# A change to a kernel

A Trainium2 kernel in raw Bass. Each change is traced through the code before it is run; then its result is given, and at the end why.

## The inputs

The reference program's inputs, by name, type and shape:

~~~text
L0_attn_x: float32 [16, 512, 256]
L0_attn_Wq: float32 [256, 256]
L0_attn_bq: float32 [256]
L0_attn_Wk: float32 [256, 256]
L0_attn_bk: float32 [256]
L0_attn_Wv: float32 [256, 256]
L0_attn_bv: float32 [256]
L0_attn_gamma: float32 [256]
L0_attn_beta: float32 [256]
L0_ffn_router_w: float32 [8, 256]
L0_ffn_experts_bias: float32 [8]
L0_ffn_w1: float32 [8, 256, 512]
L0_ffn_w3: float32 [8, 256, 512]
L0_ffn_w2: float32 [8, 512, 256]
L0_ffn_sw1: float32 [1, 256, 512]
L0_ffn_sw3: float32 [1, 256, 512]
L0_ffn_sw2: float32 [1, 512, 256]
~~~

## The kernel

This version passes the check below. Parts that the changes do not touch are left out, as marked.

~~~python
from contextlib import ExitStack
import concourse.bass as bass
from concourse import mybir
ALU = mybir.AluOpType
ACT = mybir.ActivationFunctionType
AX_X = mybir.AxisListType.X
F32 = mybir.dt.float32
R32 = mybir.dt.float32r
BF16 = mybir.dt.bfloat16
U32 = mybir.dt.uint32
I32 = mybir.dt.int32
P = 128
# ... lines 13 to 18 left out
def routed_chunks(tokens, experts, size):
    return (2 * tokens + experts * (size - 1)) // size
def region_rows(tokens, size):
    return tokens + size
def await_(engine, sem, count):
    if not isinstance(count, int) or count > 0:
        engine.wait_ge(sem, count)
def chain(engine, sem, per_batch):
    at = [0, 0]
    def begin(batch):
        at[:] = [batch, 0]
    def mark(ins):
        at[1] += 1
        ins.then_inc(sem, 1)
    def link(ins):
        mark(ins)
        engine.wait_ge(sem, at[0] * per_batch + at[1])
    def end():
        assert at[1] == per_batch, tuple(at)
    return begin, mark, link, end
def attention_phase(nc, t, part_dram, xn_dram, expert_rows, plan):
    B, S, C = t["x"].shape
    H = 16
    D = C // H
    NT = S // P
    NC = C // P
    HT = H // NC
    E = t["rw"].shape[0]
# ... lines 47 to 52 left out
    GB = 4
    GT = GB * NT
    CHUNKS = routed_chunks(B * S, E, S)
# ... lines 56 to 59 left out
    with ExitStack() as ctx:
# ... lines 61 to 72 left out
        rbias_b = sb("rbias_b", [P, E])
        one = sb("one", [1, 1])
        bcol = sb("bcol", [P, 2 * NC])
        wqk = [sb(f"wqk_{s}", [P, NC, 2 * NC, P], R32) for s in "hl"]
        wv = [sb(f"wv_{s}", [P, NC, C + E], R32) for s in "hl"]
# ... lines 78 to 81 left out
        rw_sb = ln_t[0:E, 0]
        tree1, tree2, tree3 = sb("tree1", [P, NT, 8]), sb("tree2", [P, NT, 4]), sb("tree3", [P, NT, 2])
# ... lines 84 to 102 left out
        logits = sb("logits", [P, B, NT, E])
        xrow = sb("xrow", [P, 2, NT, C])
        pick, scan = sb("pick", [P, 2, GT, E]), sb("scan", [P, GT, E])
        both, bothb = sb("both", [P, GT, E]), sb("bothb", [P, GT + 1, E], BF16)
        first_of = sb("first_of", [P, 2, GT])
        countdown, carry, carry_i = sb("countdown", [P, E]), sb("carry", [P, E]), sb("carry_i", [P, E], I32)
        region, small, small_i = sb("region", [P, E]), sb("small", [P, 3, E]), sb("small_i", [P, E], I32)
        trib, ones = sb("trib", [P, P], BF16), sb("ones", [P, P], BF16)
        chunk_at_i, chunk_at = sb("chunk_at_i", [P, CHUNKS], I32), sb("chunk_at", [P, CHUNKS])
        after = sb("after", [P, CHUNKS, E - 1])
        chunk_f = sb("chunk_f", [P, 2, CHUNKS])
# ... lines 114 to 117 left out
        (w_in, rows_in, consts, consts_dve, w_cut, rw_ps, rw_cut, setup_sem, bcol_ps, bcol_ok, pads, x_in,
         a_ready, sq_done, s1_ready, mk_ready, xt_ps, xh_done, xl_done, xn_stored, cleared,
         qk_ps, qf_ready, r1_done, b1_done, b2_done, v_ps, v_out, vaug_done, mk_ps, mk_out,
         mk_stored, s_scored, s_max, st_scored, exp_done, pv_done, ot_copied, o_ps, o_normed,
         y_stored, chain_ln, chain_small, chain_mask, mean_part, mean_ready, var_part, r0_ready, d1_ready, r1_ready, root_ready,
         rd_ready, mask_part, mask_sum, chain_neg, chain_norm, chain_quot, q_ready, normed,
         both_ready, ranks_ready, ranks_read, routes_ready, table_ready, chain_route, chain_table, filled) = [sem(n) for n in (
# ... lines 125 to 127 left out
             "st_scored exp_done pv_done ot_copied o_ps o_normed y_stored chain_ln chain_small chain_mask mean_part mean_ready var_part r0_ready d1_ready r1_ready root_ready "
# ... lines 129 to 131 left out
        qk_written, aug_loaded, nm_ready, neg_ps, neg_out, neg_stored, neg_loaded, row_in, scattered = (
            [sem(f"{n}{i}") for i in range(2)] for n in (
                "qk_written", "aug_loaded", "nm_ready", "neg_ps", "neg_out", "neg_stored", "neg_loaded", "row_in",
                "scattered"))
# ... lines 136 to 147 left out
        NU = len(s_units)
        NU2 = NU // 2
        assert len(st_units) == NU and NU % 4 == 0
# ... lines 151 to 158 left out
        AT_K = (10, 11, 15, 17)
# ... lines 160 to 168 left out
        AT_V_OUT = (26, 28, 31, 33)
        AT_MEAN, AT_CENTRE, AT_VAR = (1, 2), 4, (13, 14)
        AT_R0, AT_R1, AT_RD, AT_QUOT, AT_BITS = 18, 20, 23, 25, 27
        AT_MASKS = (40, 41, 43)
        K_BANK, V_BANK, O_BANK = (1, 0, 0, 1), (0, 1, 1, 0), (0, 0, 1, 0)
        S0, V1, R0, Q1, T1, D1, R1, SH, SL, REM, T2, T3, ROOT, RD, NRD, DH, DL, SUM, MEAN, MASK_SUM = (
            2, 1, 0, 3, 4, 5, 6, 7, 8, 9, 10, 11, 12, 13, 14, 15, 16, 17, 18, 19)
        TILE_ORDER = [t_ + NC * w for t_ in range(NC) for w in range(2)]
        AT_BEST = (4, 6, 9, 10, 12, 16)
        AT_RANK = 36
        AT_SLOT = (38, 39)
        AT_BEST_LAST = (2, 3, 4, 5, 6, 7)
        AT_RANK_LAST = 10
        AT_SLOT_LAST = (12, 13)
        AT_TABLE = (15, 17, 19)
# ... lines 184 to 192 stand in the diff
            def static(i):
                body(i, i % 2, 1 <= i <= B, 0 <= i < B, 0 <= i + 1 < B, 0 <= i + 2 < B, 0 <= i + 3 < B)
            for i in range(-3, B + 1):
                static(i)
        block = ctx.enter_context(nc.Block())
        @block.sync
        def _(sp):
            end_reg = ctx.enter_context(sp.register("end"))
            wst = qf[:].rearrange("p a (c n) -> p a c n", c=NC)
            sp.dma_start(wst[:, 0], t["wq"].rearrange("(c p) n -> p c n", p=P)).then_inc(w_in, 16)
            sp.dma_start(wst[:, 1], t["wk"].rearrange("(c p) n -> p c n", p=P)).then_inc(w_in, 16)
            sp.dma_start(wst[:, 2], t["wv"].rearrange("(c p) n -> p c n", p=P)).then_inc(w_in, 16)
            def load_x(b):
                sp.dma_start(x_sb[:], t["x"][b].rearrange("(t p) c -> p t c", p=P)).then_inc(x_in, 16)
            load_x(0)
            for dst, src in ((bv_b, t["bv"]), (rbias_b, t["rb"])):
                sp.dma_start(dst[:], src.rearrange("(a n) -> a n", a=1).to_broadcast([P, src.shape[0]])
                             ).then_inc(rows_in, 16)
            sp.dma_start(rw_sb[:], t["rw"]).then_inc(rows_in, 16)
            sp.dma_start(brow[:, 0:C], t["bq"].rearrange("(a n) -> a n", a=1)).then_inc(rows_in, 16)
            sp.dma_start(brow[:, C:2 * C], t["bk"].rearrange("(a n) -> a n", a=1)).then_inc(rows_in, 16)
            def store_norm(b):
                await_(sp, mk_ready, b + 1)
                sp.dma_start(xn_dram[b].rearrange("(t p) c -> p t c", p=P), xn[:]).then_inc(xn_stored, 16)
            def fetch(b):
# ... lines 218 to 228 stand in the diff
                                 ).then_inc(filled, 16)
            def store_parts(b, tt):
                if tt == 0:
                    for k in range(2):
                        await_(sp, aug_loaded[k], 16 * AUG_DMAS * b)
                for w in range(2):
                    await_(sp, b2_done, 2 * NC * b + 2 * tt + w + 1)
                    sp.dma_start(part_scr[w, :, tt].rearrange("a r n -> r a n"),
                                 parts[:, :, tt + NC * w, :]).then_inc(qk_written[tt], 16)
            def store_masks(b):
                await_(sp, mk_out, b + 1)
                sp.dma_start(mask_scr.rearrange("w (t p) -> (w t) p", p=P), mkT[:]).then_inc(mk_stored, 16)
            def load_aug(b, par, tt):
                heads = slice(HH * tt, HH * (tt + 1))
                for n, (qp, kp) in enumerate(PART_PAIRS):
# ... lines 244 to 251 left out
            def load_neg(b, par, tt):
# ... lines 253 to 255 left out
                sp.dma_start(q_aug[par][ROWS_S:ROWS_ST, HH * tt:HH * (tt + 1)].rearrange("a h n -> a (h n)"),
                             neg_scr[tt].rearrange("(a h) n -> a (h n)", a=2)).then_inc(neg_loaded[tt], 16)
            await_(sp, pads, 2)
            def body(i, par, tail, attend, maxima, project, norm):
                if maxima:
                    await_(sp, st_scored, NU * i)
# ... lines 262 to 264 left out
                    load_neg(i, par, 1)
                if project:
                    store_norm(i + 2)
                if norm and (not isinstance(i, int) or i + 4 < B):
                    await_(sp, a_ready, i + 4)
                    load_x(i + 4)
                if project:
                    store_parts(i + 2, 0)
                    await_(sp, qk_written[0], 16 * 2 * (i + 3))
                    store_masks(i + 2)
                if tail:
                    await_(sp, o_normed, GROUPS * i)
                    sp.dma_start(part_dram[i - 1].rearrange("(t p) c -> p t c", p=P), y[:]).then_inc(y_stored, 16)
                if project:
                    if attend:
# ... lines 280 to 294 stand in the diff
        @block.gpsimd
        def _(pool):
            gp = nc.gpsimd
            gp.memset(identf[:], 1.0).then_inc(consts, 1)
            gp.memset(cmaskf[:], 0.0).then_inc(consts, 1)
            gp.memset(half[:], 0.5).then_inc(consts, 1)
            gp.memset(one[:], 1.0).then_inc(consts, 1)
            for k, value in enumerate((1.0 / C, LN1_EPS, -1.0)):
                gp.memset(norm_consts[:, k], value).then_inc(consts, 1)
            await_(pool, consts, 7)
            gp.affine_select(out=identf[:], in_=identf[:], compare_op=ALU.is_equal, fill=0.0, base=0,
                             pattern=[[-1, P]], channel_multiplier=1).then_inc(consts, 1)
            gp.affine_select(out=cmaskf[:, 0], in_=cmaskf[:, 0], compare_op=ALU.is_ge, fill=MASKED, base=0,
                             pattern=[[-1, P]], channel_multiplier=1).then_inc(consts, 1)
            gp.affine_select(out=cmaskf[:, 1], in_=cmaskf[:, 1], compare_op=ALU.is_ge, fill=MASKED, base=0,
                             pattern=[[1, P]], channel_multiplier=-1).then_inc(consts, 1)
            gp.iota(chunk_at_i[:], pattern=[[S, CHUNKS]], base=0, channel_multiplier=0).then_inc(consts, 1)
# ... lines 312 to 319 left out
            def scatter(b, tiles):
                await_(pool, routes_ready, b // GB + 1)
                await_(pool, row_in[b % 2], 16 * (b // 2 + 1))
                for n in tiles:
                    for k in range(2):
                        at = plan["slot"][:, k, NT * b + n:NT * b + n + 1]
                        gp.indirect_dma_start(expert_rows, bass.IndirectOffsetOnAxis(ap=at, axis=0), xrow[:, b % 2, n],
                                              None).then_inc(scattered[b % 2], 16)
# ... lines 328 to 338 left out
            def fold4(a, b, final):
                small_op(gp.tensor_tensor(tree2[:], a, b, ALU.add))
                t2 = tree2[:].rearrange("p t (a b) -> p t a b", b=2)
                small_op(gp.tensor_tensor(tree3[:], t2[:, :, :, 0], t2[:, :, :, 1], ALU.add))
                return gp.tensor_tensor(final, tree3[:, :, 0], tree3[:, :, 1], ALU.add)
            def fold16(final):
                v = lanes[:].rearrange("p t (a b) -> p t a b", b=4)
                t1 = tree1[:].rearrange("p t (a b) -> p t a b", b=4)
                small_mark(gp.tensor_tensor(t1[:, :, 0], v[:, :, 0], v[:, :, 1], ALU.add))
                small_op(gp.tensor_tensor(t1[:, :, 1], v[:, :, 2], v[:, :, 3], ALU.add))
                return fold4(t1[:, :, 0], t1[:, :, 1], final)
            def small_mean(b):
                small_begin(b)
                await_(pool, mean_part, 2 * (b + 1))
                small_op(fold16(s[SUM]))
                await_(pool, a_ready, b)
                gp.tensor_tensor(s[MEAN], s[SUM], inverse, ALU.mult).then_inc(mean_ready, 1)
            def small_variance(b):
# ... lines 357 to 359 left out
                small_op(gp.tensor_tensor(s[V1], s[T1], eps, ALU.add))
                gp.tensor_tensor(s[S0], s[V1], half[:], ALU.pow).then_inc(s1_ready, 1)
            def small_step(b):
                await_(pool, r0_ready, b + 1)
                small_op(gp.tensor_tensor(s[Q1], s[V1], s[R0], ALU.mult))
                small_op(gp.tensor_tensor(s[T1], s[Q1], s[S0], ALU.add))
                gp.tensor_tensor(s[D1], s[T1], half[:], ALU.mult).then_inc(d1_ready, 1)
            def small_root(b):
# ... lines 368 to 372 left out
                small_op(gp.tensor_tensor(s[T1], s[REM], s[REM], ALU.add))
# ... lines 374 to 378 left out
                gp.tensor_tensor(s[ROOT], s[T1], s[D1], ALU.add).then_inc(root_ready, 1)
# ... lines 380 to 390 left out
            def quotient(b):
# ... lines 392 to 397 left out
                await_(pool, b1_done, 2 * NC * b)
                quot(gp.tensor_tensor(ln_t[:], ln_q[:], high_root, ALU.mult))
                quot(gp.tensor_tensor(ln_t[:], ln_t[:], ln_a[:], ALU.subtract))
                quot(gp.tensor_tensor(product, ln_q[:], low_root, ALU.mult))
                quot(gp.tensor_tensor(ln_t[:], ln_t[:], product, ALU.add))
                quot(gp.tensor_tensor(product, ln_t[:], minus_reciprocal, ALU.mult))
                quot_end()
                await_(pool, xn_stored, 16 * b)
                await_(pool, xt_ps, NC * b)
                gp.tensor_tensor(xn[:], ln_q[:], product, ALU.add).then_inc(normed, 1)
            await_(pool, rows_in, 16 * 5)
            def body(i, par, tail, attend, maxima, project, norm):
                mine = scattered_in(i)
                one = mine[0] if len(mine) == 1 else None
                if norm:
# ... lines 413 to 431 stand in the diff
                    small_step(i + 3)
                if project:
                    second(i + 2, 3)
# ... lines 435 to 450 stand in the diff
        def _(act):
            fn = nc.scalar.activation
            def exps(b, u):
                g, j, h, heads = st_units[u]
                w = S - P * j
                await_(act, st_scored, NU * b + u + 1)
                if u == first_unit[g, j]:
                    await_(act, pv_done, NPV * b + NT * g + j - 1)
                fn(pT[:, j % 2, h:h + heads, 0:w], unit_view(st_ps[u % 2], heads, w), ACT.Exp).then_inc(exp_done, 1)
            def copy_out(b, g):
                await_(act, pv_done, NPV * b + NT * (g + 1))
                await_(act, o_ps, GROUPS * b + g - 1)
                fn(oTs[:, g % 2], oT[g % 2][:], ACT.Copy).then_inc(ot_copied, 1)
            def copy_neg(b, tt):
# ... lines 465 to 480 left out
            def body(i, par, tail, attend, maxima, project, norm):
                for s in range(NU):
# ... lines 483 to 495 left out
                    if s in AT_K and project:
                        tile_out(i + 2, AT_K.index(s))
# ... lines 498 to 507 left out
                    if s == AT_SQUARE and norm:
# ... lines 509 to 514 left out
        def _(dve):
# ... lines 516 to 524 left out
            for e in range(E):
                setup_mark(vec.memset(countdown[:, e:e + 1], float(E - e)))
# ... lines 527 to 550 left out
            rwp = misc[0][:, 0:NC * E].rearrange("p (c e) -> p c e", c=NC)
            setup(vec.tensor_copy(wv[0][:, :, C:C + E], rwp))
            vec.tensor_tensor(wv[1][:, :, C:C + E], rwp, wv[0][:, :, C:C + E].bitcast(F32), ALU.subtract
# ... lines 554 to 560 left out
            def row_sums(rows_, h):
                t_ = slice(2 * h, 2 * h + 2)
                return vec.tensor_reduce(lanes[:, t_], rows_[:, t_].rearrange("p t (k l) -> p t l k", l=16), AX_X,
                                         ALU.add)
# ... lines 565 to 575 left out
            def ln_var(b, h):
                if h == 0:
                    await_(dve, sq_done, b + 1)
                t_ = slice(2 * h, 2 * h + 2)
                vec.tensor_reduce(lanes[:, t_, 0:8], ln_t[:, t_].rearrange("p t (w k) -> p t w k", k=C // 8), AX_X,
                                  ALU.add).then_inc(var_part, 1)
# ... lines 582 to 626 left out
            def values_out(b, q):
# ... lines 628 to 631 left out
                vec.tensor_tensor(vtmp[:, q], bank[:, 0:C], bv_b[:], ALU.add)
                vec.tensor_tensor(logits[:, b, q], bank[:, C:C + E], rbias_b[:], ALU.add).then_inc(v_out, 1)
            def row_maximum(b, u):
                q, h, heads, keys = s_units[u]
                await_(dve, s_scored, NU * b + u + 1)
                vec.tensor_reduce(mx[:, q, h:h + heads], unit_view(s_ps[u % 2], heads, keys), AX_X, ALU.max
                                  ).then_inc(s_max, 2)
            def minus_maxima(b, tt):
                m = mx[:, :, HH * tt:HH * (tt + 1)]
                await_(dve, s_max, 2 * NU * b + 2 * NU2 * (tt + 1))
# ... lines 642 to 645 left out
            def normalise(b, g):
# ... lines 647 to 649 left out
                vec.tensor_tensor(rsum[:], om[:, :, :, D], mq[:, b].rearrange("p (t o) -> p t o", o=1).to_broadcast(
                    [P, NT, GH]), ALU.add).then_inc(chain_norm, 1)
# ... lines 652 to 658 left out
            wide = [P, GT, E]
# ... lines 660 to 663 left out
            def group_scores(g, a):
                if a:
                    return both[:]
                return logits[:, GB * g:GB * (g + 1)].rearrange("p b t e -> p (b t) e")
            def best_value(g, a):
                if a == 0:
                    route_begin(g)
                    await_(dve, v_out, NT * GB * (g + 1))
# ... lines 672 to 677 left out
            def first_pick(g):
                route(vec.tensor_tensor(pick[:, 0], across(countdown[:]), each(first_of[:, 0]), ALU.is_equal))
                route(vec.scalar_tensor_tensor(both[:], pick[:, 0], LOWEST, group_scores(g, 0), ALU.mult, ALU.add))
            def second_pick(g):
                route(vec.tensor_tensor(pick[:, 1], across(countdown[:]), each(first_of[:, 1]), ALU.is_equal))
                vec.tensor_tensor(bothb[:, 0:GT], pick[:, 0], pick[:, 1], ALU.add).then_inc(both_ready, 1)
            def group_ranks(g):
                await_(dve, ranks_ready, g + 1)
                counts = misc[0][:, 0:(GT + 1) * E].rearrange("p (t e) -> p t e", e=E)
                route(vec.tensor_tensor(both[:], counts[:, 0:GT], across(carry[:]), ALU.add))
                vec.tensor_tensor(carry[:], counts[:, GT], carry[:], ALU.add).then_inc(ranks_read, 1)
                await_(dve, ranks_read, g + 1)
            def group_slots(g):
                for a in range(2):
                    route(vec.tensor_tensor(scan[:], pick[:, a], both[:], ALU.mult))
                    route(vec.tensor_reduce(plan["slot_f"][:, a, GT * g:GT * (g + 1)], scan[:], AX_X, ALU.add))
# ... lines 694 to 715 left out
            def table_sizes():
                table_mark(vec.tensor_copy(carry_i[:], carry[:]))
                table(vec.tensor_scalar(small[:, 0], carry[:], float(S - 1), None, ALU.add))
# ... lines 719 to 723 left out
                table_mark(vec.tensor_scalar(gaps, sizes, -1.0, float(STRIDE), ALU.mult, ALU.add))
                table(vec.tensor_copy(small[:, 0], sizes))
            def table_ends():
                cur, reach = 0, 1
                while reach < E:
                    table_mark(vec.tensor_copy(small[:, 1 - cur, 0:reach], small[:, cur, 0:reach]))
                    table(vec.tensor_tensor(small[:, 1 - cur, reach:], small[:, cur, reach:],
                                            small[:, cur, 0:E - reach], ALU.add))
                    cur, reach = 1 - cur, 2 * reach
                assert cur == 1
            def table_chunks():
                shape = [P, CHUNKS, E - 1]
                ends, skips = (r[:, 0:E - 1].rearrange("p (o e) -> p o e", o=1).to_broadcast(shape)
                               for r in (small[:, 1], gaps))
                at = chunk_at[:].rearrange("p (r o) -> p r o", o=1).to_broadcast(shape)
                table(vec.tensor_tensor(after[:], at, ends, ALU.is_ge))
                table(vec.tensor_reduce(chunk_f[:, 0], after[:], AX_X, ALU.add))
                table(vec.tensor_tensor(after[:], after[:], skips, ALU.mult))
                table(vec.tensor_reduce(chunk_f[:, 1], after[:], AX_X, ALU.add))
                table(vec.tensor_tensor(chunk_f[:, 1], chunk_f[:, 1], chunk_at[:], ALU.add))
                table(vec.tensor_scalar(chunk_f[:, 1], chunk_f[:, 1], carry[:, E - 1:E], None, ALU.min))
                vec.tensor_copy(plan["expert"][:], chunk_f[:, 0])
                vec.tensor_copy(plan["row"][:], chunk_f[:, 1]).then_inc(table_ready, 1)
            def body(i, par, tail, attend, maxima, project, norm):
                for s in range(NU):
# ... lines 749 to 762 left out
                    if maxima and s in (NU2 - 1, NU - 1):
                        minus_maxima(i + 1, s // NU2)
                    if group_at(i) is not None:
# ... lines 766 to 784 left out
                    if norm:
# ... lines 786 to 809 left out
        def _(pe):
# ... lines 811 to 813 left out
            for c in range(NC):
                last = tp(misc[0][:, E * c:E * (c + 1)], rw_sb[:, P * c:P * (c + 1)], identf[0:E, 0:E])
            last.then_inc(rw_ps, 1)
            await_(pe, w_cut, 2)
            for u in range(2 * NC):
                last = mm(misc[1][:, u:u + 1], browp[0:1, P * u:P * (u + 1)], one[:], start=True, stop=True)
# ... lines 820 to 836 left out
            def values(b, q):
                for c in range(NC):
                    last = three(misc[V_BANK[q]][:, 0:C + E], [xhl[:, a, c, P * q:P * (q + 1)] for a in range(2)],
# ... lines 840 to 844 left out
            def row_scores(b, par, u):
                if u % NU2 == 0:
                    await_(pe, aug_loaded[u // NU2], 16 * AUG_DMAS * (b + 1))
                await_(pe, s_max, 2 * NU * b + 2 * (u - 1))
# ... lines 849 to 861 left out
            def column_scores(b, par, u):
                if u % NU2 == 0:
                    await_(pe, neg_loaded[u // NU2], 16 * (b + 1))
                await_(pe, exp_done, NU * b + u - 1)
# ... lines 866 to 872 left out
                last.then_inc(st_scored, 1)
            def weigh(b, par, g, j):
                if (g, j) == (0, 0):
                    await_(pe, vaug_done, b + 1)
                await_(pe, exp_done, NU * b + last_unit[g, j] + 1)
# ... lines 878 to 889 left out
            def ranks(g):
                await_(pe, both_ready, g + 1)
                width = (GT + 1) * E
                picks = bothb[:].rearrange("p t e -> p (t e)")
                mm(misc[0][:, 0:width], trib[:], picks, start=True, stop=False, skip_group_check=True)
                for n in range(1, GT + 1):
                    last = mm(misc[0][:, E * n:width], ones[:], picks[:, 0:width - E * n], start=False, stop=n == GT,
                              skip_group_check=True)
                last.then_inc(ranks_ready, 1)
            def body(i, par, tail, attend, maxima, project, norm):
                for s in range(NU):
# ... lines 901 to 907 left out
                    if s == AT_ROWS[3] and tail:
                        await_(pe, v_out, NT * (min(i + 2, B) if isinstance(i, int) else i + 2))
                        await_(pe, o_normed, GROUPS * i - 2)
                        if group_at(i - 1) is not None:
                            await_(pe, ranks_read, group_at(i - 1) + 1)
                        output_rows(i - 1, 3)
                    if project:
# ... lines 915 to 922 left out
                        if s == AT_K[0]:
                            await_(pe, xl_done, NC * (b + 1))
                            project_tile(b, 0)
                        if s == AT_K[1]:
# ... lines 927 to 930 left out
                        if s == AT_K[2]:
                            await_(pe, qf_ready, 2 * NC * b + 2)
                            project_tile(b, 2)
                        if s == AT_K[3]:
                            await_(pe, mk_out, b + 1)
                            project_tile(b, 3)
                    if s == AT_ROWS[0] and attend:
# ... lines 938 to 940 left out
                        if group_at(i) is not None and not project:
# ... lines 942 to 977 left out
                    if group_at(i) is not None and project and s == AT_RANK:
# ... lines 979 to 981 left out
                    if group_at(i) is not None and not project and s == AT_RANK_LAST:
# ... lines 983 to 995 left out
def ffn_phase(nc, t, part_dram, xn_dram, expert_rows, plan, out):
    B, S, C = t["x"].shape
    E, _, HID = t["w1"].shape
    NT, NC, NH = S // P, C // P, HID // P
    TILES = B * NT
    CHUNKS = routed_chunks(B * S, E, S)
    STEPS = CHUNKS + B
    assert CHUNKS % 2 == 1 and CHUNKS >= 2 * B + 4
    PIECES = 6
    ACC, GOT = 4, 3
    expert_results = nc.dram_tensor("expert_results", (CHUNKS * S, C), F32, kind="Internal").ap()
    with ExitStack() as ctx:
# ... lines 1008 to 1013 left out
        acc = sb("acc", [P, ACC, NT, C])
        got = sb("got", [P, GOT, 2, NT, C])
        w_raw = sb("w_raw", [P, 2, 3, NC * HID])
        w_up = [[sb(f"w_up_{s}{i}", [P, 2, NC, HID], R32) for s in "hl"] for i in range(2)]
        w_dn = [[sb(f"w_dn_{s}{i}", [P, NH, C], R32) for s in "hl"] for i in range(2)]
        xr = sb("xr", [P, NT, C])
        xc = [sb(f"xc{i}", [P, 2, NC, S], R32) for i in range(2)]
        hid = [[sb(f"hid_{s}{i}", [P, NH, S], R32) for s in "hl"] for i in range(2)]
# ... lines 1022 to 1030 left out
        place = sb("place", [P, 2, TILES], U32)
        gu = [ps(f"gu{i}", [P, 2, 512]) for i in range(2)]
        yp = ps("yp", [P, NT, C])
# ... lines 1034 to 1037 left out
        acc_in = [sem(f"acc_in{i}") for i in range(ACC)]
        gathered = [sem(f"gathered{i}") for i in range(GOT)]
        (w_high, w_low, xr_in, xt_ps, xh_done, xl_done, gu_ready, silu_done, h_done, hh_done, hl_done, y_ready, y_out,
         y_stored, stored, gate_chain, exp_ready, consts, final_chain, final_done, params_in, norm_in, res_in,
         sum_ready, res_ready, row_sums, mean_ready, centred, vs_done, out_chain, y_scaled, norm_read,
         norm_stored, placed) = [sem(n) for n in (
             "w_high w_low xr_in xt_ps xh_done xl_done gu_ready silu_done h_done hh_done hl_done y_ready y_out "
             "y_stored stored gate_chain exp_ready consts final_chain final_done params_in norm_in res_in "
             "sum_ready res_ready row_sums mean_ready centred vs_done out_chain y_scaled norm_read "
             "norm_stored placed").split()]
        def known(v):
            return isinstance(v, int)
        def piece(q, par):
# ... lines 1051 to 1053 left out
            m = NH // 2 * (q - 4)
            raw = w_raw[:, par, 2, C * m:C * (m + NH // 2)].rearrange("p (m n) -> p m n", n=C)
            return w_dn[par][0][:, m:m + NH // 2], w_dn[par][1][:, m:m + NH // 2], raw
        def routed(engine, step):
# ... lines 1058 to 1064 left out
            for r in range(2 * B + 2, CHUNKS):
                step(r, r % 2, None, B if r < 2 * B + 4 else None)
        def shared(step):
            for c in range(B):
                step(CHUNKS + c, (CHUNKS + c) % 2, c)
        block = ctx.enter_context(nc.Block())
        @block.sync
        def _(sp):
            expert_reg = ctx.enter_context(sp.register("expert"))
            row_reg = ctx.enter_context(sp.register("row"))
            def load_w(k, par, w1, w3, w2):
                if not known(k) or k >= 2:
                    sp.wait_ge(w_low, (k - 1) * PIECES)
                for a, (w, parts) in enumerate(((w1, NC), (w3, NC), (w2, NH))):
# ... lines 1079 to 1082 left out
            def load_routed(k, par):
                sp.reg_load(expert_reg, plan["expert"][0:1, bass.ds(k, 1)])
                e = sp.snap(expert_reg)
                load_w(k, par, *(t[n].rearrange("e c n -> (e c) n")[bass.ds(e * t[n].shape[1], t[n].shape[1]), :]
                                 for n in ("w1", "w3", "w2")))
            def chunk_rows(r):
                sp.reg_load(row_reg, plan["row"][0:1, bass.ds(r, 1)])
                row = sp.snap(row_reg)
                return expert_rows[bass.ds(row, S), :]
            def load_x(n, src):
                if not known(n) or n:
                    sp.wait_ge(xt_ps, NC * n)
                sp.dma_start(xr[:], src.rearrange("(t p) c -> p t c", p=P)).then_inc(xr_in, 16)
            def load_acc(c):
                sp.wait_ge(norm_stored, 16 * (c + 2))
                if c >= ACC:
                    sp.wait_ge(stored, 16 * (c - ACC + 1))
                sp.dma_start(acc[:, c % ACC], part_dram[c].rearrange("(t p) c -> p t c", p=P)
                             ).then_inc(acc_in[c % ACC], 16)
            def load_norm(pair):
                sp.wait_ge(norm_read, pair)
                for dst, src in ((out_y, part_dram), (out_sum, xn_dram)):
                    sp.dma_start(dst, src[pair - 1].rearrange("(t p) c -> p t c", p=P)).then_inc(norm_in, 16)
            def load_residual(pair):
                sp.dma_start(out_res, t["x"][pair - 1].rearrange("(t p) c -> p t c", p=P)).then_inc(res_in, 16)
            def store_norm(pair):
                sp.wait_ge(norm_read, pair + 1)
                sp.dma_start(part_dram[pair - 1].rearrange("(t p) c -> p t c", p=P), out_whole
                             ).then_inc(norm_stored, 16)
            def store_result(r):
                sp.wait_ge(y_out, r + 1)
                sp.dma_start(expert_results[bass.ds(r * S, S), :].rearrange("(t p) c -> p t c", p=P), yo[:]
                             ).then_inc(y_stored, 16)
# ... lines 1116 to 1121 stand in the diff
                else:
                    load_x(r + 2, chunk_rows(r + 2))
                if not known(r) or r:
                    store_result(r - 1)
                if par == 0 and begins is not None:
                    load_norm(begins)
                if known(r) and r == CHUNKS - 2:
                    load_shared(CHUNKS)
                elif not known(r) or r < CHUNKS - 2:
                    load_routed(r + 2, par)
                if par == 0 and begins is not None:
                    load_residual(begins)
                if par == 1 and ends is not None:
                    store_norm(ends)
            def shared_step(n, par, c):
                if c == 0:
                    store_result(CHUNKS - 1)
                    load_acc(0)
# ... lines 1140 to 1148 stand in the diff
            load_routed(0, 0)
            load_x(1, chunk_rows(1))
            load_routed(1, 1)
            for dst, src in ((gamma_b, t["gamma"]), (beta_b, t["beta"])):
# ... lines 1153 to 1160 stand in the diff
            gp.memset(ident[:], 1.0).then_inc(consts, 1)
            for k, value in enumerate((1.0 / C, LN2_EPS, -0.5, -0.5, 1.5)):
                gp.memset(fixed[:, k], value).then_inc(consts, 1)
            pool.wait_ge(consts, 6)
            gp.affine_select(out=ident[:], in_=ident[:], compare_op=ALU.is_equal, fill=0.0, base=0,
                             pattern=[[-1, P]], channel_multiplier=1).then_inc(consts, 1)
            def cut_low(k, par, pieces=range(PIECES)):
                for q in pieces:
# ... lines 1169 to 1183 stand in the diff
            def norm_beta(pair):
                pool.wait_ge(res_in, 16 * pair)
                gp.tensor_tensor(out_res, out_res, beta_b[:].rearrange("p (o c) -> p o c", o=1).to_broadcast(
                    [P, NT, C]), ALU.add).then_inc(res_ready, 1)
            def norm_root(pair):
                pool.wait_ge(vs_done, pair)
                gp.tensor_tensor(outs[2], vs[:], fixed[:, 0], ALU.mult).then_inc(out_chain, 1)
                pool.wait_ge(out_chain, 8 * pair - 7)
                gp.tensor_tensor(outs[3], outs[2], fixed[:, 1], ALU.add).then_inc(out_chain, 1)
                pool.wait_ge(out_chain, 8 * pair - 6)
                gp.tensor_tensor(outs[4], outs[3], fixed[:, 2], ALU.pow).then_inc(out_chain, 1)
                pool.wait_ge(out_chain, 8 * pair - 5)
                gp.tensor_tensor(outs[5], outs[4], outs[4], ALU.mult).then_inc(out_chain, 1)
                pool.wait_ge(out_chain, 8 * pair - 4)
                gp.tensor_tensor(outs[6], outs[5], outs[3], ALU.mult).then_inc(out_chain, 1)
# ... lines 1199 to 1201 left out
                gp.tensor_tensor(outs[6], outs[5], fixed[:, 4], ALU.add).then_inc(out_chain, 1)
                pool.wait_ge(out_chain, 8 * pair - 1)
                gp.tensor_tensor(outs[8], outs[6], outs[4], ALU.mult).then_inc(out_chain, 1)
            def norm_end(pair):
                pool.wait_ge(y_scaled, pair)
                pool.wait_ge(res_ready, pair)
                pool.wait_ge(norm_stored, 16 * pair)
                gp.tensor_tensor(out_whole, out_y, out_res, ALU.add).then_inc(norm_read, 1)
            def step(r, par, begins, ends):
                if par == 1 and begins is not None:
                    norm_sum(begins)
                cut_low(r + 1, 1 - par, (0, 1))
                if par == 0 and ends is not None:
                    norm_end(ends)
                if par == 1 and begins is not None:
                    norm_beta(begins)
                    norm_root(begins)
                cut_low(r + 1, 1 - par, range(2, PIECES))
            cut_low(0, 0)
            pool.wait_ge(params_in, 32)
# ... lines 1222 to 1229 stand in the diff
            def cut_high(k, half, pieces):
                for q in pieces:
                    high, _, raw = piece(q, half)
                    if q == 0:
                        act.wait_ge(w_in[half], 24 * (k - half) + 48)
                    fn(high, raw, ACT.Copy).then_inc(w_high, 1)
            def tile(n, par, m):
                act.wait_ge(gu_ready, NH * n + m + 1)
                fn(sil[:, m % 2], gu[m % 2][:, 0], ACT.Silu).then_inc(silu_done, 1)
                act.wait_ge(h_done, NH * n + m + 1)
                fn(hid[par][0][:, m], hf[:, m % 2], ACT.Copy).then_inc(hh_done, 1)
            def x_high(n, par):
                for c in range(NC):
                    act.wait_ge(xt_ps, NC * n + c + 1)
                    fn(xc[par][:, 0, c], xt[:, c], ACT.Copy).then_inc(xh_done, 1)
            def routed_step(r, par, begins, ends):
# ... lines 1246 to 1248 left out
                if par == 0 and ends is not None:
                    norm_scale(ends)
                if par == 1 and begins is not None:
                    norm_squares(begins)
                if not known(r) or r:
# ... lines 1254 to 1257 left out
                if not known(r) or r:
                    act.wait_ge(y_ready, r)
                cut_high(r + 1, 1 - par, (4, 5))
                tile(r, par, 3)
            def shared_step(n, par, c):
# ... lines 1263 to 1265 left out
                if c == 0:
                    copy_result(CHUNKS - 1)
                for m in range(1, NH):
# ... lines 1269 to 1277 left out
            def copy_result(r):
                act.wait_ge(y_ready, r + 1)
                if not known(r) or r:
                    act.wait_ge(y_stored, 16 * r)
                fn(yo[:], yp[:], ACT.Copy).then_inc(y_out, 1)
# ... lines 1283 to 1295 left out
        def _(dve):
            vec = nc.vector
            _, _, link, _ = chain(dve, gate_chain, 0)
            def tile(n, par, m):
                if not known(n) or NH * n + m >= 2:
                    dve.wait_ge(hl_done, NH * n + (m - 1))
                dve.wait_ge(silu_done, NH * n + m + 1)
                vec.tensor_tensor(hf[:, m % 2], sil[:, m % 2], gu[m % 2][:, 1], ALU.mult).then_inc(h_done, 1)
                dve.wait_ge(hh_done, NH * n + m + 1)
# ... lines 1305 to 1311 left out
            def add_shared(c):
                dve.wait_ge(y_ready, CHUNKS + c + 1)
                dve.wait_ge(acc_in[c % ACC], 16 * (c // ACC + 1))
                at = acc[:, c % ACC]
                vec.tensor_tensor(at, yp[:], at, ALU.add).then_inc(y_out, 1)
            def norm_centre(pair):
                dve.wait_ge(sum_ready, pair)
                vec.tensor_reduce(outs[0], out_sum, AX_X, ALU.add).then_inc(row_sums, 1)
                dve.wait_ge(mean_ready, pair)
                for i in range(NT):
                    last = vec.scalar_tensor_tensor(out_y[:, i], out_sum[:, i], sm2[:, 1, i:i + 1], gamma_b[:],
                                                    ALU.add, ALU.mult)
                last.then_inc(centred, 1)
            def routed_step(r, par, begins, ends):
                tile(r, par, 0)
                x_low(r + 1, 1 - par)
                if par == 1 and begins is not None:
                    norm_centre(begins)
                for m in range(1, NH):
                    tile(r, par, m)
# ... lines 1332 to 1338 stand in the diff
                    at = acc[:, c % ACC, i]
# ... lines 1340 to 1346 stand in the diff
                    x_low(n + 1, 1 - par)
# ... lines 1348 to 1358 stand in the diff
            link(vec.tensor_scalar(gate[:, 2], gate[:, 1], 1.0, None, ALU.add))
            link(vec.reciprocal(gate[:, 3], gate[:, 2]))
            link(vec.tensor_tensor(gate[:, 4], gate[:, 1], gate[:, 3], ALU.mult))
            x_low(0, 0)
            at = plan["slot_f"][:]
            for e in range(1, E):
                link(vec.tensor_scalar(passed[:], plan["slot_f"][:], float(region_rows(B * S, S) * e),
                                       plan["gaps"][:, e - 1:e], ALU.is_ge, ALU.mult))
                link(vec.tensor_tensor(place_f[:], at, passed[:], ALU.subtract))
                at = place_f[:]
            vec.tensor_copy(place[:], place_f[:]).then_inc(placed, 1)
# ... lines 1370 to 1378 stand in the diff
            PRODUCTS = ((0, 0), (0, 1), (1, 0))
            def transposes(n):
                pe.wait_ge(xr_in, 16 * (n + 1))
                if not known(n) or n:
                    pe.wait_ge(xl_done, NC * n)
                for c in range(NC):
                    for i in range(NT):
                        last = tp(xt[:, c, P * i:P * (i + 1)], xr[:, i, P * c:P * (c + 1)], ident[:])
                    last.then_inc(xt_ps, 1)
            def up(n, m, par, wpar):
                if not known(n) or NH * n + m >= 2:
                    pe.wait_ge(h_done, NH * n + (m - 1))
                for a in range(2):
                    k = 0
                    for c in range(NC):
                        for x, y in PRODUCTS:
                            last = mm(gu[m % 2][:, a], w_up[wpar][x][:, a, c, P * m:P * (m + 1)], xc[par][:, y, c],
                                      start=k == 0, stop=k == 3 * NC - 1)
                            k += 1
                last.then_inc(gu_ready, 1)
            def down(n, par, wpar):
                pe.wait_ge(hl_done, NH * (n + 1))
                if not known(n) or n:
                    pe.wait_ge(y_out, n)
                for i in range(NT):
                    j = 0
                    for m in range(NH):
                        for x, y in PRODUCTS:
# ... lines 1407 to 1412 stand in the diff
                pe.wait_ge(xl_done, NC * (r + 1))
                up(r, 0, par, par)
                transposes(r + 1)
                if not known(r) or r:
                    pe.wait_ge(w_low, PIECES * r)
                    down(r - 1, 1 - par, 1 - par)
                for m in range(1, NH):
                    up(r, m, par, par)
            def shared_step(n, par, c):
                wpar = CHUNKS % 2
                pe.wait_ge(w_low, PIECES * (CHUNKS + 1))
                pe.wait_ge(xl_done, NC * (n + 1))
                up(n, 0, par, wpar)
                if c < B - 1:
                    transposes(n + 1)
                down(n - 1, 1 - par, wpar if c else 1 - wpar)
                for m in range(1, NH):
# ... lines 1430 to 1434 left out
            down(STEPS - 1, (STEPS - 1) % 2, CHUNKS % 2)
def program(nc, t, out):
    B, S, C = t["x"].shape
    E, NT = t["rw"].shape[0], S // P
    part_dram = nc.dram_tensor("attention_sum", (B, S, C), F32, kind="Internal").ap()
    xn_dram = nc.dram_tensor("layernorm_rows", (B, S, C), F32, kind="Internal").ap()
    rows = E * region_rows(B * S, S)
    expert_rows = nc.dram_tensor("expert_rows", (rows, C), F32, kind="Internal").ap()
    chunks = routed_chunks(B * S, E, S)
    with (nc.sbuf_tensor("slot", [P, 2, B * NT], U32) as slot, nc.sbuf_tensor("best", [P, 2, B * NT], F32) as best,
          nc.sbuf_tensor("chunk_expert", [P, chunks], I32) as chunk_expert,
          nc.sbuf_tensor("slot_f", [P, 2, B * NT], F32) as slot_f, nc.sbuf_tensor("gaps", [P, E], F32) as gaps,
# ... lines 1447 to 1470 left out
~~~

## The check

Each version is built for the chip and then run in the instruction-level simulator with its race detector on. The run must end, and the outputs must be finite and agree with the reference within bounds. A version can fail by a data race, a semaphore race, a deadlock, NaN or inf, wrong values, a read of memory that it has not written, or a refusal by the build. The simulator fills memory that was never written with NaN and refuses most reads of bytes that still belong to an earlier tile.

## Change 1, to the kernel above

~~~diff
--- before.py
+++ after.py
@@ -184,9 +184,9 @@
         def group_at(i):
             return (i - 2) // GB if i >= 2 and (i - 2) % GB == 0 and i < B else None
         def scattered_in(i):
-            if i == B - 1:
-                return list(range(B - GB, B))
-            return [i - 3] if 3 <= i < B - 1 else []
+            if i >= B - 2:
+                return {B - 2: [B - 5, B - 4, B - 3], B - 1: [B - 2, B - 1]}.get(i, [])
+            return [i - 3] if i >= 3 else []
         def unit_view(bank, heads, width):
             return bank[:, 0:heads * width].rearrange("p (h k) -> p h k", h=heads)
         def iterations(engine, body):
@@ -218,11 +218,9 @@
                 await_(sp, scattered[b % 2], 16 * 2 * NT * (b // 2))
                 await_(sp, xn_stored, 16 * (b + 1))
                 sp.dma_start(xrow[:, b % 2], xn_dram[b].rearrange("(t p) c -> p t c", p=P)).then_inc(row_in[b % 2], 16)
-            def fill_ends():
+            def fill_ends(experts):
                 await_(sp, table_ready, 1)
-                for k in range(2):
-                    await_(sp, scattered[k], 16 * 2 * NT * (B // 2))
-                for e in range(E):
+                for e in experts:
                     sp.reg_load(end_reg, carry_i[0:1, e:e + 1])
                     end = sp.snap(end_reg)
                     sp.dma_start(expert_rows[bass.ds(end, S), :].rearrange("(t p) c -> p t c", p=P), zeros[:]
@@ -280,15 +278,19 @@
                         await_(sp, st_scored, NU * i + NU2)
                     load_aug(i + 2, par, 0)
                     store_parts(i + 2, 1)
+                for b in scattered_in(i)[2:]:
+                    fetch(b)
+                if i == B - 2:
+                    fill_ends(range(E // 2))
                 if maxima:
                     load_neg(i + 1, 1 - par, 0)
                 for b in scattered_in(i + 1)[:2]:
                     fetch(b)
-                for b in scattered_in(i)[2:]:
-                    fetch(b)
                 if i == B - 1:
-                    fill_ends()
+                    fill_ends(range(E // 2, E))
             iterations(sp, body)
+            for k in range(2):
+                await_(sp, scattered[k], 16 * 2 * NT * (B // 2))
             await_(sp, filled, 16 * E)
             await_(sp, xn_stored, 16 * B)
             await_(sp, y_stored, 16 * B)
@@ -413,19 +415,24 @@
                     small_mean(i + 3)
                 for b in mine if one is None else []:
                     scatter(b, range(NT))
-                if one is not None:
-                    await_(pool, neg_loaded[1], 16 * (i + 1))
-                    scatter(one, [0])
+                def beside_projection(n):
+                    if one is not None:
+                        await_(pool, st_scored, NU * i + AT_K[n])
+                        scatter(one, [n])
+                if norm:
+                    small_mean(i + 3)
+                beside_projection(0)
+                beside_projection(1)
                 if project:
                     second(i + 2, 0)
                     second(i + 2, 1)
                     third(i + 2, 0)
-                if one is not None:
-                    scatter(one, [1])
+                beside_projection(2)
                 if project:
                     third(i + 2, 1)
                 if norm:
                     small_variance(i + 3)
+                beside_projection(3)
                 if project:
                     second(i + 2, 2)
                 if norm:
@@ -435,16 +442,11 @@
                     third(i + 2, 2)
                 if norm:
                     small_root(i + 3)
-                if one is not None:
-                    scatter(one, [2])
                 if project:
                     third(i + 2, 3)
                 if norm:
                     small_parts(i + 3)
                     quotient(i + 3)
-                if one is not None:
-                    scatter(one, [3])
-                if norm:
                     small_mask(i + 3)
             iterations(pool, body)
         @block.scalar
@@ -1116,6 +1118,11 @@
             def store_out(c):
                 sp.wait_ge(final_done, c + 1)
                 sp.dma_start(out[c].rearrange("(t p) c -> p t c", p=P), acc[:, c % ACC]).then_inc(stored, 16)
+            def store_half(h):
+                sp.wait_ge(final_done, B + h)
+                t_ = slice(NT // 2 * h, NT // 2 * (h + 1))
+                sp.dma_start(out[B - 1].rearrange("(t p) c -> p t c", p=P)[:, t_], acc[:, (B - 1) % ACC, t_]
+                             ).then_inc(stored, 16)
             def routed_step(r, par, begins, ends):
                 if known(r) and r >= CHUNKS - 2:
                     load_x(r + 2, xn_dram[r + 2 - CHUNKS])
@@ -1140,9 +1147,10 @@
                     load_acc(1)
                 if c < B - 2:
                     load_x(n + 2, xn_dram[c + 2])
+                if c >= 2:
+                    store_out(c - 2)
+                if c < B - 2:
                     load_acc(c + 2)
-                if c:
-                    store_out(c - 1)
             sp.sem_inc(norm_read, 1)
             sp.sem_inc(norm_stored, 16)
             load_x(0, chunk_rows(0))
@@ -1153,8 +1161,10 @@
                 sp.dma_start(dst[:], src.rearrange("(a n) -> a n", a=1).to_broadcast([P, C])).then_inc(params_in, 16)
             routed(sp, routed_step)
             shared(shared_step)
-            store_out(B - 1)
-            sp.wait_ge(stored, 16 * B)
+            store_out(B - 2)
+            for h in range(2):
+                store_half(h)
+            sp.wait_ge(stored, 16 * (B + 1))
         @block.gpsimd
         def _(pool):
             gp = nc.gpsimd
@@ -1169,15 +1179,22 @@
                     high, low, raw = piece(q, par)
                     pool.wait_ge(w_high, k * PIECES + (q + 1))
                     gp.tensor_tensor(low, raw, high.bitcast(F32), ALU.subtract).then_inc(w_low, 1)
-            def gather(c):
+            def gather(c, i):
                 if c >= GOT:
                     pool.wait_ge(final_done, c - GOT + 1)
                 for k in range(2):
+                    at = place[:, k, NT * c + i:NT * c + i + 1]
+                    gp.indirect_dma_start(got[:, c % GOT, k, i], None, expert_results,
+                                          bass.IndirectOffsetOnAxis(ap=at, axis=0)
+                                          ).then_inc(gathered[c % GOT], 16)
+            def gathers():
+                for j in range(2 * NT):
+                    pool.wait_ge(gu_ready, NH * CHUNKS + NH - 1 + j // 2)
+                    gather(j // NT, j % NT)
+                for c in range(2, B):
                     for i in range(NT):
-                        at = place[:, k, NT * c + i:NT * c + i + 1]
-                        gp.indirect_dma_start(got[:, c % GOT, k, i], None, expert_results,
-                                              bass.IndirectOffsetOnAxis(ap=at, axis=0)
-                                              ).then_inc(gathered[c % GOT], 16)
+                        pool.wait_ge(gu_ready, NH * (CHUNKS + c) + (1, 1, 2, 3)[i])
+                        gather(c, i)
             def norm_sum(pair):
                 pool.wait_ge(norm_in, 32 * pair)
                 gp.tensor_tensor(out_sum, out_sum, out_y, ALU.add).then_inc(sum_ready, 1)
@@ -1222,8 +1239,7 @@
             routed(pool, step)
             pool.wait_ge(placed, 1)
             pool.wait_ge(y_stored, 16 * CHUNKS)
-            for c in range(B):
-                gather(c)
+            gathers()
         @block.scalar
         def _(act):
             fn = nc.scalar.activation
@@ -1332,7 +1348,10 @@
             def complete(c, k):
                 if k == 0:
                     dve.wait_ge(gathered[c % GOT], 16 * 2 * NT * (c // GOT + 1))
-                    dve.wait_ge(y_out, CHUNKS + c + 1)
+                    if c < B - 1:
+                        dve.wait_ge(y_out, CHUNKS + c + 1)
+                    else:
+                        dve.wait_ge(acc_in[c % ACC], 16 * (c // ACC + 1))
                 else:
                     dve.wait_ge(final_chain, c + 1)
                 for i in range(NT):
@@ -1340,7 +1359,13 @@
                     last = vec.scalar_tensor_tensor(at, got[:, c % GOT, k, i],
                                                     gate[:, 3 + k, NT * c + i:NT * c + i + 1], at,
                                                     ALU.mult, ALU.add)
-                last.then_inc((final_chain, final_done)[k], 1)
+                last.then_inc(final_done if k and c < B - 1 else final_chain, 1)
+            def add_half(h):
+                dve.wait_ge(final_chain, B + 1)
+                dve.wait_ge(y_ready, STEPS + h)
+                t_ = slice(NT // 2 * h, NT // 2 * (h + 1))
+                at = acc[:, (B - 1) % ACC, t_]
+                vec.tensor_tensor(at, yp[:, t_], at, ALU.add).then_inc(final_done, 1)
             def shared_step(n, par, c):
                 tile(n, par, 0)
                 if c < B - 1:
@@ -1348,11 +1373,11 @@
                 if c:
                     add_shared(c - 1)
                 tile(n, par, 1)
-                if c:
-                    complete(c - 1, 0)
+                if c >= 2:
+                    complete(c - 2, 0)
                 tile(n, par, 2)
-                if c:
-                    complete(c - 1, 1)
+                if c >= 2:
+                    complete(c - 2, 1)
                 tile(n, par, 3)
             link(vec.tensor_tensor(gate[:, 0], plan["best"][:, 1], plan["best"][:, 0], ALU.subtract))
             dve.wait_ge(exp_ready, 1)
@@ -1370,9 +1395,11 @@
             dve.wait_ge(params_in, 32)
             routed(dve, routed_step)
             shared(shared_step)
-            add_shared(B - 1)
-            for k in range(2):
-                complete(B - 1, k)
+            for c in range(B - 2, B):
+                for k in range(2):
+                    complete(c, k)
+            for h in range(2):
+                add_half(h)
         @block.tensor
         def _(pe):
             mm, tp = nc.tensor.matmul, nc.tensor.transpose
@@ -1407,6 +1434,8 @@
                             last = mm(yp[:, i], hid[par][x][:, m, P * i:P * (i + 1)], w_dn[wpar][y][:, m],
                                       start=j == 0, stop=j == 3 * NH - 1)
                             j += 1
+                    if known(n) and n == STEPS - 1 and i == NT // 2 - 1:
+                        last.then_inc(y_ready, 1)
                 last.then_inc(y_ready, 1)
             def routed_step(r, par, begins, ends):
                 pe.wait_ge(w_low, PIECES * r + 4)
~~~

### Trace

1. Hunks in order:
 - `scattered_in`: batches per iteration.
 - `fill_ends(experts)`: split in two; its `scattered` waits move to the end.
 - sp body: order of `fetch`, `fill_ends`, `load_neg`.
 - pool body: `beside_projection` on `st_scored`, a `small_mean(i + 3)` call, scatters moved; touches `chain_small`, `mean_ready`, `tree1..3`, `s[SUM]`, `s[MEAN]`.
 - `store_half`, `store_out` lag, `stored` total.
 - `gather(c, i)`/`gathers`: paced by `gu_ready`.
 - `complete`/`add_half`: `final_chain`, `final_done`, `y_ready`, `yp`, `acc`.
 - `down`: one extra `y_ready` on the last step.

2. Schedule of scatters. Taking B = 16 as a trial: i = 3..13 give `[i - 3]`, that is 0..10; i = 14 gives 11, 12, 13; i = 15 gives 14, 15; i = 16 gives `.get(i, [])`, empty. All 16 batches appear once. Batch 12 needs `routes_ready` 4, from group 3, where `group_at(14)` = 3. The DVE makes that in iteration 14, so the pool only waits there.

3. Fetches. At i = 13 the `[:2]` loop fetches 11 and 12; at i = 14 the `[2:]` loop fetches 13, waiting on `scattered[1]` for batch 11, issued by the pool in iteration 14 from routes of group 2. At i = 14 the later loop fetches 14 (after 12) and 15 (after 13). `xrow` slots alternate by parity, and each fetch waits for the earlier scatter of its slot. No cycle is visible.

4. Could `fill_ends` before the scatters collide in `expert_rows`? It writes S rows from `end`, the row after an expert's last token. A region has `tokens + size` rows, so the zeros stay inside their region, past every scattered row. The earlier `scattered` waits therefore protected disjoint rows; the sp queue still waits on both totals before its end. `table_ready` at i = B - 2 comes from the DVE's `AT_TABLE` slots in the non-projecting group iteration, before the `load_neg(i + 1, ...)` that sp delays. That closes on the printed order.

5. Pool body, new text. The printed kernel has `mine = ...`, `one = ...`, `if norm:` and then line 413, which the hunk shows as the context line `small_mean(i + 3)`. That line is kept. After the scatter loop and the new function the hunk adds:
`if norm:` / `small_mean(i + 3)`.
No line removes the first call. Is `small_mean` thus executed twice per batch? With i = -3, `norm` is 0 <= 0 < B, true; both calls run with b = 0. Nothing between them is exclusive: `mine` is empty and `one` is None. It is called twice.

6. First call by hand, b = 0. `small_begin(0)` sets `at` to `[0, 0]`. `mean_part` reaches 2. `small_mark` on `t1[:, :, 0]` makes count 1; `small_op` on `t1[:, :, 1]` makes 2 and waits for 2; `tree2` makes 3, wait 3; `tree3` makes 4, wait 4; `s[SUM]` makes 5, wait 5. Then `s[MEAN]` is written with `mean_ready` +1. Here `chain_small` is 5.

7. Second call, b = 0. `small_begin(0)` resets `at` to `[0, 0]` while the hardware count stays 5. The write of `t1[:, :, 0]` heads for count 6, and that of `t1[:, :, 1]` for 7; the wait after it is for 2, already met. `tree2 = a + b` then reads `tree1` with no effective wait on its writers; `tree3` reads `tree2` after a wait for 3, also met; `s[SUM]` follows after a wait for 4, and `s[MEAN]` after a wait for 5. Every link of the second chain is open.
Does queue order cover this on Pool? The Trainium skill's GPSIMD page says completion gates only what waits on the instruction's semaphore and does not hold back the next Pool instruction; its measured stale read concerns partitions of another core, and these operands stay on the same partitions. So that page alone does not prove stale bytes here, but the passing code links every such dependency by semaphore.

8. A cross-engine consequence does not rest on that. The first `mean_ready` increment is the release of the mean to its consumer. The call site of the consumer is left out, but `mean_ready` and `AT_CENTRE` name it: the centring step follows the mean. Once `mean_ready` is 1 the centring may read `s[MEAN]` while the second call rewrites it. The second call also re-reads `lanes`, which `ln_var` on the DVE overwrites with `lanes[:, t_, 0:8]`; that write is held by `sq_done`, a consequence of the centred rows, and nothing shown makes it wait for the second call.

9. The excess continues. From then on, `chain_small` is 5 ahead for batch 0, so waits in `small_variance`, `small_step` and `small_root` (`at[0] * per_batch + at[1]`) are met early: `s[V1]` after `s[T1]`, and `s[T1]` after `s[Q1]`, become unlinked. For b = 1, 10 ahead. `mean_ready` is 2 after batch 0, so a wait for `b + 1` = 2 can pass before batch 1's mean is written: another unordered read of `s[MEAN]`.

10. Could the build refuse, or the run hang instead? `end()` asserts `at[1] == per_batch`; the reset by the second `begin` drops the duplicate from the Python count, so the assertion holds. All waits are monotone `wait_ge`, and extra increments only release earlier. Neither occurs from this.

11. `beside_projection(n)` waits `st_scored` at NU·i + 10, 11, 15, 17, for i in 3..B - 3, where attend is true. The first two waits precede every `second(i + 2, ...)`, the last two come between `second(i + 2, 1)` and `second(i + 2, 2)`; whether an earlier column score needs that work rests on left-out lines, and none shown makes a cycle.

12. FFN tail. `final_done` gets c + 1 for c <= B - 2, ending at B - 1; `add_half(0)` and `(1)` make B and B + 1, and `store_half(h)` waits B + h. `final_chain` reaches B + 1 with `complete(B - 1, 1)`. The last `down` makes `y_ready` STEPS after tile NT/2 - 1 and STEPS + 1 at its end; `add_half(h)` waits STEPS + h. `load_acc(c + 2)` waits `stored` 16·(c - 1), which `store_out(c - 2)`, just issued, supplies. The `stored` total 16·(B + 1) equals B - 1 whole plus two half stores. `gather(3, ...)` waits `final_done` 1, given in shared step 2. `complete(B - 1, 0)` waits on `acc_in` instead of `y_out`, right since the shared sum is now added last. These close.

13. Weighing. The duplicated `small_mean` is certain from the first prologue trip: its chain waits are stale, and the mean is rewritten after release. The same `lanes` give the same values at first, so unordered access is met before any numerical difference. The increments of each affected semaphore come in one engine's order, which makes a semaphore race the weaker forecast. A data race on `tree1`, `tree2` or `s[MEAN]` is expected first.

Verdict before the run: it fails with a data race (chance of passing: 4 in 100).

### Result

The version failed with a data race.

~~~text
RaceCondition: Single-core race (core 0)
READ(tree1) without proper synchronization with prior op WRITE(tree1) which is Pool instruction #27, but this READ is only synchronized with Pool instructions through #25.
Prior Instruction I-1170 :  PL TensorTensor wait:S[mean_part]>=2 out=[dt.float32@tree1_set:[[32, 128], [8, 4], [1, 4]]] in=[dt.float32@lanes_set:[[64, 128], [16, 4], [1, 4]], dt.float32@lanes_set+4:[[64, 128], [16, 4], [1, 4]]] op=AluOpType.add  update:S[chain_small]++1
Current Instruction I-1173 :  PL TensorTensor wait:S[chain_small]>=2 out=[dt.float32@tree2_set:[[16, 128], [1, 16]]] in=[dt.float32@tree1_set:[[32, 128], [8, 4], [1, 4]], dt.float32@tree1_set+4:[[32, 128], [8, 4], [1, 4]]] op=AluOpType.add  update:S[chain_small]++1
~~~

## Trying a fix

Steps 5 to 7 found this: small_mean(i + 3) runs twice per norm trip. I-1170 is the repeated `t1[:, :, 0]` write, and I-1173 is the `tree2` read, whose chain_small>=2 was already met. One call must go; dropping the one before `beside_projection(0)` keeps the mean ahead of the scatters.

~~~diff
--- before.py
+++ after.py
@@ -420,6 +420,4 @@
                         await_(pool, st_scored, NU * i + AT_K[n])
                         scatter(one, [n])
-                if norm:
-                    small_mean(i + 3)
                 beside_projection(0)
                 beside_projection(1)
~~~

With one call per batch, chain_small again equals the Python count, and mean_ready rises once per batch, so each link waits for its own writer. The patch adds no new wait or count. The risk is a fault hidden behind this early stop: the st_scored waits on Pool, the earlier fills beside scatters into expert_rows, or the reordered FFN tail. Their printed counts close, but some left-out lines carry the order. Chance of passing: 80 in 100.

The patched version passed the check.

The run confirms that the repeated call was the fault the check met, and that nothing it hid fails the check; the patched version was not run on a chip. It cures the fault, gives up no part of the change, and adds no order. No other printed place repeats such a call. The moved scatters, the earlier fills and the FFN tail passed together, so no run tested any of those hunks alone.

## Why change 1 failed

The rule is that a read must be ordered after the write it depends on; where a counting wait gives that order, its count must be one that cannot be reached before that write is done. It comes from the message, which asks for order after the prior write, and from `link`, whose `at[0] * per_batch + at[1]` assumes one pass per batch. Before the change, the single call protected these lines.

On a chip, the GPSIMD page says completion does not hold back the next Pool instruction, but its measured stale read concerns another core's partitions; these accesses start at the same partition. Harm is unclear (not run).

The trace in hindsight. Steps 5 to 7 decided it, and they hold: the retained first call, the reset of `at`, and the stale waits. Step 8 rested on left-out centring lines, and step 9's `mean_ready` claim and step 11's order on waits that are not shown; step 3's slot waits are printed. The failing run settles the `tree1` race; it stopped there, so the later `s[MEAN]` hazards stay not run. The patched version's pass bears out steps 4, 11 and 12 for the simulator: the check met no fault there.

To carry over. When a diff adds or moves a call that resets a semaphore chain counting in absolute values per batch, check, in the context lines too, that the call still runs once per batch, since a repeated call then meets its own chain waits already satisfied.
